# A change to a kernel

A Trainium2 kernel in raw Bass. Each change is traced through the code before it is run; then its result is given, and at the end why.

## The inputs

From the reference program:

~~~python
kernel_name = 'mk_gps_d2_gnn_r8_ede1a0'
~~~

The reference program's inputs, by name, type and shape:

~~~text
x: float32 [384, 1024]
src: int32 [12288]
dst: int32 [12288]
edge_type_5: int32 [12288]
L0_gnn_edge_type_weights: float32 [4]
L0_gnn_wq: float32 [1024, 1024]
L0_gnn_bq: float32 [1024]
L0_gnn_wk: float32 [1024, 1024]
L0_gnn_bk: float32 [1024]
L0_gnn_wv: float32 [1024, 1024]
L0_gnn_bv: float32 [1024]
L0_gnn_wiq: float32 [1024, 1024]
L0_gnn_biq: float32 [1024]
L0_gnn_wik: float32 [1024, 1024]
L0_gnn_bik: float32 [1024]
L0_gnn_wiv: float32 [1024, 1024]
L0_gnn_biv: float32 [1024]
L0_gnn_wo: float32 [1024, 1024]
L0_gnn_bo: float32 [1024]
L0_mix_beta: float32 [16]
L0_mix_Wq: float32 [1024, 1024]
L0_mix_bq: float32 [1024]
L0_mix_Wk: float32 [1024, 1024]
L0_mix_bk: float32 [1024]
L0_mix_Wv: float32 [1024, 1024]
L0_mix_bv: float32 [1024]
L0_mix_Wo: float32 [1024, 1024]
L0_mix_bo: float32 [1024]
L0_ffn_wqkv: float32 [24, 1024]
L0_ffn_w1: float32 [8, 704, 1024]
L0_ffn_w2: float32 [8, 1024, 352]
L1_gnn_W: float32 [1024, 1024]
L1_gnn_a: float32 [1, 2048]
L1_mix_W_Q: float32 [1024, 1024]
L1_mix_W_K: float32 [1024, 1024]
L1_mix_W_V: float32 [1024, 1024]
L1_mix_W_fc: float32 [1024, 1024]
L1_mix_gamma: float32 [1024]
L1_mix_beta: float32 [1024]
L1_ffn_centroids: float32 [8, 1024]
L1_ffn_w1: float32 [8, 1024, 512]
L1_ffn_b1: float32 [8, 512]
L1_ffn_w2: float32 [8, 512, 1024]
L1_ffn_b2: float32 [8, 1024]
L1_ffn_gamma: float32 [8, 1024]
L1_ffn_beta: float32 [8, 1024]
~~~

## The kernel

This version passes the check below. Parts that the changes do not touch are left out, as marked.

~~~python
from contextlib import ExitStack
import numpy as np
import concourse.bass as bass
from concourse import mybir
F32 = mybir.dt.float32
F16 = mybir.dt.float16
BF16 = mybir.dt.bfloat16
I32 = mybir.dt.int32
U32 = mybir.dt.uint32
ALU = mybir.AluOpType
ACT = mybir.ActivationFunctionType
AX = mybir.AxisListType
P = 128
N = 384
NB = N // P
D = 1024
KB = D // P
# ... lines 18 to 21 left out
GT_ = 8
# ... lines 23 to 26 left out
NE = 8
F1 = 512
FB1 = F1 // P
SLOTS = 8
EPS = 1e-5
# ... lines 32 to 34 left out
CH_O = CH_B + 24
CH_L1 = CH_O + 16
CH_F1 = CH_L1 + 40
CHUNKS = CH_F1 + 64
UPW = 2 * 2 * F0
CAP = 128
LAST = F0 - 2 * P
ROUNDS = NB - 1
HC = CAP // 2
# ... lines 44 to 51 left out
C_GAM = 112
C_BET = 176
C_EW = 240
NCOLS = 244
TP0 = 2 * NB
T_A = TP0
T_B = T_A + 48
T_O = T_B + 16
T_LN2 = T_O
# ... lines 61 to 66 stand in the diff
PR_NUM = PR_KV + 8
EW, GL, G2, ZE, EL, AF = range(1, 7)
MIXED, ALBC, AFF = range(1, 4)
DIAG, CETS = range(1, 3)
class RouteSems:
    def __init__(self, sem, tag):
        self.assigned = sem(tag + "assigned")
        self.ranked = sem(tag + "ranked")
        self.flagged = sem(tag + "flagged")
        self.slots = sem(tag + "slots")
        self.listed = sem(tag + "listed")
        self.rows_known = sem(tag + "rows_known")
# ... lines 79 to 82 left out
class PassSems:
    def __init__(self, sem, tag, kind, over):
        self.gathered = sem(tag + "gathered")
        self.weights = over and sem(tag + "weights")
        self.xt_ready = sem(tag + "xt_ready")
        self.xt_done = sem(tag + "xt_done")
# ... lines 89 to 100 left out
        self.eng, self.sem, self.n, self.off = eng, sem, 0, 0
# ... lines 102 to 110 left out
def program(nc, x, stream, c32, c16, cols_d, edges_d, erows_d, up0_d, dn0_d, wqkv_d, cent_d,
            bo_g, bo_m, a_lr, gam_d, bet_d, b2_d,
            xs, ys, yo, keys_d, w_lo, w_hi, n_lo, n_hi, out):
    with ExitStack() as ctx:
        def sb(name, shape, dt=F32):
            return ctx.enter_context(nc.sbuf_tensor(name, shape, dt))
        def sem(name):
            return ctx.enter_context(nc.semaphore(name))
        ring = sb("ring", [P, SLOTS, 1024])
        xr = sb("xr", [P, NB, D])
        xn = sb("xn", [P, NB, D])
        xnT = sb("xnT", [P, KB, N])
        Y = sb("Y", [P, 6, KB * N])
        G = sb("G", [P, 9216])
        mask = sb("mask", [P, NB, N])
        CT = sb("CT", [P, NB, N])
        rows = sb("rows", [P, 2, D])
        k32 = sb("k32", [P, c32.shape[1]])
        k16 = sb("k16", [P, c16.shape[1]], F16)
        cols = sb("cols", [P, NCOLS])
        scale = sb("scale", [P, 64])
# ... lines 132 to 148 left out
        cent = sb("cent", [P, KB, NE])
# ... lines 150 to 152 left out
        mv = sb("mv", [P, NB, 2])
        ve = sb("ve", [P, NB])
# ... lines 155 to 157 left out
        rstd = sb("rstd", [P, NB])
# ... lines 159 to 165 left out
        bank = [ctx.enter_context(nc.psum_tensor(f"bank{i}", [P, 512], F32)) for i in range(8)]
        ident = k32[:, 0:128]
        bdx = k32[:, 128:258]
        bd = k32[:, 128:256]
        later = k32[:, 258:386]
        ones = k32[:, 386:514]
        iota8 = k32[:, 514:538].rearrange("p (b e) -> p b e", b=NB)
        ebase = k32[:, 538:562]
        beyond = k32[:, 562:563]
        same = k32[:, 563:691]
        hbase = k32[:, 691:715]
        iota = k16[:, 0:384]
# ... lines 178 to 183 stand in the diff
            return Y[:, s, :].rearrange("p (k n) -> p k n", k=KB)
        def YN(s):
            return Y[:, s, :].rearrange("p (b d) -> p b d", b=NB)
        landed = [sem(f"landed{r}") for r in range(SLOTS)]
        chunk_used = sem("chunk_used")
# ... lines 189 to 193 left out
        dn_in = sem("dn_in")
        dn_last = sem("dn_last")
        xs_stored = sem("xs_stored")
        back_in = [sem(f"back_in{b}") for b in range(NB)]
        R0, R1 = RouteSems(sem, "r0_"), RouteSems(sem, "r1_")
        M0, M1s = PassSems(sem, "m0_", 0, False), PassSems(sem, "m1_", 1, False)
        O0, O1 = PassSems(sem, "o0_", 0, True), PassSems(sem, "o1_", 1, True)
        l1_rows_in = sem("l1_rows_in")
        b2_in = sem("b2_in")
        ostep = [sem("o0_step"), sem("o1_step")]
        dstep = sem("dstep")
        astep = sem("astep")
        gstep = sem("gstep")
        var_ready = sem("var_ready")
# ... lines 208 to 210 left out
        pe_output = sem("pe_output")
        pe_input = sem("pe_input")
        xn_ready = sem("xn_ready")
# ... lines 214 to 244 left out
        block_done = sem("block_done")
# ... lines 246 to 249 left out
        product_taken = sem("product_taken")
        zf_done = sem("zf_done")
        xh_ready = sem("xh_ready")
# ... lines 253 to 263 left out
        S = G[:, 0:4 * NB * N].rearrange("p (u b n) -> p u b n", u=4, b=NB)
        PT = G[:, 4608:4608 + 4 * NB * N].rearrange("p (u b n) -> p u b n", u=4, b=NB)
        XgT = [Y[:, a, o:o + 1024].rearrange("p (k n) -> p k n", k=KB) for a, o in ((0, 0), (2, 1024))]
        Xg = Y[:, 0, 1024:2048]
# ... lines 268 to 270 left out
        hT = Y[:, 1, 1920:2432].rearrange("p (f n) -> p f n", f=4)
        ringf = ring[:].rearrange("p r n -> p (r n)")
        dnb = Y[0:LAST, 2, 0:1024]
        dnb_over = G[0:LAST, 8192:9216]
        slot = Y[:, 5, 0:1536].bitcast(F16).rearrange("p (b e n) -> p b e n", b=NB, e=NE)
# ... lines 276 to 281 stand in the diff
        CET = G[:, 1040:1040 + NB * N].rearrange("p (b n) -> p b n", b=NB)
        eT = G[:, 2304:2304 + NB * N].rearrange("p (b n) -> p b n", b=NB)
        dg = G[:, 3456:3456 + NB * P].rearrange("p (b n) -> p b n", b=NB)
        rden = Y[:, 3, 0:2 * N].rearrange("p (q n) -> p q n", q=2)
        rsm = G[:, 3860:3860 + NB]
        rsi = G[:, 3864:3864 + NB]
        a_l = Y[:, 5, 0:1024]
        a_r = Y[:, 5, 1024:2048]
        prod = Y[:, 5, 2048:3072]
        b2row = Y[:, 5, 2048:3072]
# ... lines 292 to 301 stand in the diff
        def _(sp):
            for b in range(NB):
                sp.dma_start(xr[:, b, :], x[b * P:(b + 1) * P, :]).then_inc(x_in[b], 16)
            def load(r, c):
                sp.dma_start(ring[:, r, :], stream[c]).then_inc(landed[r], 16)
# ... lines 307 to 314 left out
            def load_keys(layer):
                for q in range(2):
                    sp.dma_start(rows[:, q, :].rearrange("p (t n) -> p t n", t=GT_),
                                 keys_d[bass.ds((layer + HG * q) * GT_, GT_), :].unsqueeze(0)
                                 .to_broadcast([P, GT_, P])).then_inc(key_rows_in, 16)
            def next_chunk(g, r):
                sp.wait_ge(chunk_used, 8 * g - 7 + r)
                load(r, 8 * g + r)
# ... lines 323 to 337 left out
            def load_dn(e):
                sp.dma_start(ringf[:, 6144:8192].rearrange("p (k n) -> p k n", k=2),
                             dn0_d[e, 0:2 * P, :].rearrange("(k p) n -> p k n", p=P)).then_inc(dn_in, 16)
                sp.dma_start(dnb, dn0_d[e, 2 * P:F0, :]).then_inc(dn_in, 16)
            for j in range(4):
                sp.wait_ge(chunk_used, CH_L1 - 8 + ((j + 1) * UPW - 1) // 1024 + 1)
                load_up(0, j)
            sp.wait_ge(chunk_used, CH_L1)
# ... lines 346 to 350 left out
            def next_up(e):
                for j in range(4):
                    sp.wait_ge(M0.up_used, 4 * e - 3 + j)
                    load_up(e, j)
            next_up(1)
            with sp.Fori(2, NE) as e:
                next_up(e)
                sp.wait_ge(M0.dn_used, e - 1)
                load_dn(e - 1)
            sp.wait_ge(M0.up_used, 4 * NE)
            for b in range(NB):
                sp.wait_ge(back_in[b], 32)
            for r in range(6):
                load(r, CH_L1 + r)
# ... lines 365 to 377 stand in the diff
                    sp.wait_ge(quarter_in[r], 16 * NE + 32 * i)
                sp.dma_start(w2_of[i][r], stream[CH_F1 + 16 * i + 8 + r]).then_inc(quarter_in[r % 4], 16)
            def load_b2(i):
# ... lines 381 to 400 stand in the diff
                    sp.wait_ge(M1s.up_used, 4 * i - 7 + j)
                    for r in (j, 4 + j):
                        load_w1(i, r)
            for i in range(1, PAIRS):
                if i < PAIRS - 1:
                    for j in range(4):
                        sp.wait_ge(M1s.dn_used, 4 * i - 3 + j)
# ... lines 408 to 411 left out
                sp.wait_ge(M1s.y_done, i)
# ... lines 413 to 418 left out
        def _(pool):
# ... lines 420 to 463 left out
            pool.wait_ge(xn_ready, NB)
            for b in range(NB):
                pool.tensor_tensor(xr[:, b, :], xr[:, b, :], rows[:, 0, :], ALU.add).then_inc(bias_added, 1)
            pool.wait_ge(bias_added, NB)
            pool.dma_start(rows[:, 0, :], gam_d.to_broadcast([P, D])).then_inc(l1_rows_in, 16)
            pool.dma_start(rows[:, 1, :], bet_d.to_broadcast([P, D])).then_inc(l1_rows_in, 16)
            def gather(dst, src, col, done):
# ... lines 471 to 483 stand in the diff
                for b in range(NB):
                    for c in range(choices):
                        gather(back[:, c * NB + b, :], ys, 8 + c * NB + b, back_in[b])
            def overflow(R, S, kind, choices, rounds, last):
                for v in range(rounds * NE):
# ... lines 489 to 491 left out
                    if kind == 0:
                        for j in range(4):
                            pool.dma_start(G[:, j * UPW:(j + 1) * UPW], up0_d[e, j]).then_inc(S.weights, 16)
# ... lines 495 to 498 left out
                    else:
                        for r in range(SLOTS):
                            c = CH_F1 + 16 * (e // 2) + 8 * (r // 4) + 4 * (e % 2) + r % 4
                            pool.dma_start(G[:, r * 1024:(r + 1) * 1024], stream[c]).then_inc(S.weights, 16)
                        pool.dma_start(b2row, b2_d[e].to_broadcast([P, D])).then_inc(S.weights, 16)
# ... lines 504 to 527 left out
        def _(act):
# ... lines 529 to 534 left out
            def store_block(src, b):
                act.dma_start(xs[b * P:(b + 1) * P, :], src[:, b, :]).then_inc(xs_stored, 16)
            def seed(n, b=0, z=NB):
                act.wait_ge(var_ready, n + 1)
                act.activation(lnv[:, b:z], ve[:, b:z], ACT.Sqrt).then_inc(rstd_seed, 1)
            def evict_block(first, b):
                for i in range(2):
                    act.wait_ge(tp_ready, first + 2 * b + i + 1)
                    act.activation(xnT[:, 4 * i:4 * i + 4, b * P:(b + 1) * P],
                                   bank[i][:].rearrange("p (k n) -> p k n", k=4), ACT.Copy).then_inc(t_evicted, 1)
# ... lines 545 to 560 left out
            def evict_T(layer, m):
                if isinstance(layer, int):
                    dst = Y[:, layer, m * N:(m + 1) * N]
                    sc = scale[:, layer * 8 + m:layer * 8 + m + 1]
                    bi = sbias[:, layer * 8 + m:layer * 8 + m + 1]
                else:
                    dst = Y[:, bass.ds(layer, 1), m * N:(m + 1) * N].rearrange("p a n -> p (a n)")
# ... lines 568 to 592 left out
            with act.Fori(0, 2) as j:
                for m in range(KB):
                    act.wait_ge(chunk_used, CH_B + 8 * j + m + 1)
                    act.activation(Y[:, bass.ds(j, 1), m * N:(m + 1) * N].rearrange("p a n -> p (a n)"),
                                   bank[m % 2][:, 0:N], ACT.Identity,
                                   bias=sbias[:, bass.ds(j * 8 + 48 + m, 1)],
                                   scale=scale[:, bass.ds(j * 8 + 48 + m, 1)]).then_inc(t_evicted, 1)
# ... lines 600 to 643 left out
            def rows_T(S, v, kind, e, buf=0):
                for i in range(2):
# ... lines 646 to 649 left out
                    else:
                        for k in range(4):
                            g = 8 * e + 4 * i + k
                            last = act.activation(XgT[buf][:, 4 * i + k, :], bank[i][:, k * P:(k + 1) * P], ACT.Identity,
                                                  scale=cols[:, bass.ds(g + C_GAM, 1)],
                                                  bias=cols[:, bass.ds(g + C_BET, 1)])
                    last.then_inc(S.xt_done, 1)
            def act_hidden(S, v, kind, e):
# ... lines 658 to 660 left out
                else:
                    act.wait_ge(S.ht_ready, v + 1)
                    for f in range(FB1):
                        last = act.activation(hT[:, f, :], bank[4][:, f * P:(f + 1) * P], ACT.Relu,
                                              bias=cols[:, bass.ds(4 * e + C_B1 + f, 1)])
                    last.then_inc(S.ht_done, 1)
            def output(S, v, kind, rows_out, free):
# ... lines 668 to 675 left out
                act.dma_start(rows_out[bass.ds(v * CAP, CAP), :], Yb).then_inc(S.y_stored, 16)
            def act_experts(S):
# ... lines 678 to 688 left out
                with act.Fori(1, NE // 2 - 1) as i:
                    for q in range(2):
                        turn(2 * i + q, q)
                turn(NE - 2, 0)
                turn(NE - 1, 1, last=True)
                output(S, NE - 1, 0, ys, True)
            def pair_rows_T(i):
# ... lines 696 to 707 stand in the diff
                for f in range(FB1):
                    for a in range(2):
                        g = C_B1 + 4 * (2 * i + a) + f
                        last = act.activation(hT[:, f, a * HC:(a + 1) * HC],
                                              bank[4][:, f * P + a * HC:f * P + (a + 1) * HC], ACT.Relu,
                                              bias=cols[:, g:g + 1])
                last.then_inc(M1s.ht_done, 1)
# ... lines 715 to 743 left out
            for half in range(2):
                act.wait_ge(chunk_used, CH_L1 + 16 + 4 * half + 4)
# ... lines 746 to 748 left out
                                   ACT.Copy).then_inc(hkv_done, 1)
            act.wait_ge(act_input, EL)
            act.activation(Y[:, 5, :], Y[:, 5, :], ACT.Exp).then_inc(act_output, 1)
# ... lines 752 to 769 stand in the diff
            act_overflow(R1, O1, 1, 1, ROUNDS1)
        @block.tensor
        def _(pe):
            def turn_block(base, normed_before, b):
                pe.wait_ge(xn_ready, normed_before + b + 1)
                for i in range(2):
                    pe.wait_ge(t_evicted, base + 2 * b + i - 1)
                    for k in range(4):
                        last = pe.transpose(bank[i][:, k * P:(k + 1) * P],
                                            xn[:, b, (4 * i + k) * P:(4 * i + k + 1) * P], ident)
                    last.then_inc(tp_ready, 1)
            def logits(base, W, n, b):
                pe.wait_ge(t_evicted, base + 2 * b + 2)
                for k in range(KB):
                    last = pe.matmul(bank[2][:, b * n:(b + 1) * n], xtok(k, b), W[:, k, :],
# ... lines 785 to 796 stand in the diff
                        last.then_inc(chunk_used, 1)
                if b < NB - 1 and stop:
                    last.then_inc(block_done, 1)
            def chunk_T(r, rhs, free, arrived, to):
                pe.wait_ge(landed[r], arrived)
# ... lines 802 to 805 left out
                last.then_inc(chunk_used, 1)
            def chunk_N(r, lhs, k0, half, arrived, start, stop, before=None):
                pe.wait_ge(landed[r], arrived)
                for k in range(2):
                    for b in range(NB):
                        if before:
                            before(k, b)
                        last = pe.matmul(bank[2 + 3 * half + b][:], lhs(k0 + k, b),
                                         ring[:, r, k * 512:(k + 1) * 512],
                                         start=(start and k == 0), stop=(stop and k == 1), skip_group_check=True)
                last.then_inc(chunk_used, 1)
            def layer_N(g, lhs, arrived, wait_half):
# ... lines 818 to 822 left out
            def tok(area):
                v = YT(area)
                return lambda k, b: v[:, k, b * P:(b + 1) * P]
            def xtok(k, b):
                return xnT[:, k, b * P:(b + 1) * P]
            def first_keys():
                pe.wait_ge(edges_ready, 2)
                for g in range(2):
                    for t in range(GT_):
                        dst = bank[4 + 2 * g + t // 4][:, (t % 4) * P:(t % 4 + 1) * P]
# ... lines 833 to 930 left out
            arrived = 16 * (CH_O // 8 + 2)
            pe.wait_ge(biases_and_gates_in, 64)
            for b in range(NB):
# ... lines 934 to 937 left out
                if b:
                    if b == 1:
                        pe.wait_ge(x1_done, NB)
                    logits(T_LN2, wqkv, 3 * NE, b - 1)
# ... lines 942 to 955 stand in the diff
                    pe.wait_ge(R.slots, e + 1 if turns == NE else min(e, 1) + 1)
                    for b in range(NB):
                        last = pe.matmul(bank[3 if e == 0 else 4][:, e:e + 1], of(b, e), token[:, b:b + 1],
# ... lines 959 to 961 left out
            def turn_rows(S, v, first=False):
                pe.wait_ge(S.gathered, 16 * v + 16)
                if not first:
                    pe.wait_ge(S.xt_done, 2 * v)
                for i in range(2):
# ... lines 967 to 969 left out
                    last.then_inc(S.xt_ready, 1)
            def up(S, v, kind, W, arrived, buf=0):
                pe.wait_ge(S.xt_done, 2 * v + 2)
# ... lines 973 to 1076 left out
            def arr(g):
                return lambda r: 16 * (CH_L1 // 8 + g + 1)
# ... lines 1079 to 1102 left out
            for a in range(8):
                if a == 0:
                    pe.wait_ge(product_taken, 1)
                if a >= 2:
                    pe.wait_ge(product_taken, PR_KV + a - 1)
# ... lines 1108 to 1111 left out
            def attend(a):
                pe.wait_ge(t_evicted, T_Q + a + 1)
                if a < 2:
                    pe.wait_ge(product_taken, PR_KV)
                else:
                    pe.wait_ge(product_taken, PR_NUM + a - 1)
# ... lines 1118 to 1120 left out
            for m in range(KB):
                if m == 0:
                    pe.wait_ge(product_taken, PR_NUM)
                chunk_T(m, lambda k: xnT[:, k, :], T_Q + m - 1, arr(3)(m), m % 2)
# ... lines 1125 to 1153 stand in the diff
                                             XgT[i % 2][:, 2 * j + k, a * HC:(a + 1) * HC], w1_of[i][4 * a + j][:, k * 512:(k + 1) * 512],
                                             start=(j == 0 and k == 0), stop=(j == 3 and k == 1),
                                             skip_group_check=True)
                    last.then_inc(M1s.up_used, 1)
            def down_pair(i):
                pe.wait_ge(M1s.ht_done, i + 1)
                if i:
                    pe.wait_ge(M1s.y_done, i)
                for kk in range(2):
                    for half in range(2):
                        j = 2 * kk + half
                        pe.wait_ge(quarter_in[j], 16 * NE + 32 * i + 32)
                        for k in range(2):
                            for a in range(2):
                                last = pe.matmul(bank[5 + half][a * HC:(a + 1) * HC, :],
                                                 hT[:, 2 * kk + k, a * HC:(a + 1) * HC],
                                                 w2_of[i][4 * a + j][:, k * 512:(k + 1) * 512],
# ... lines 1171 to 1189 stand in the diff
                    down_pair(i - 1)
                if i + 2 < PAIRS:
                    turn_pair_rows(i + 2)
                turn_hidden(M1s, i, 1)
# ... lines 1194 to 1196 left out
        def _(v):
            step = Chain(v, dstep)
            tt, ts, stt = v.tensor_tensor, v.tensor_scalar, v.scalar_tensor_tensor
            def half_stats(src, b, half):
                return v.bn_stats(st[:, b, 6 * half:6 * half + 6], src[:, b, half * 512:(half + 1) * 512])
            def aggregate(b):
# ... lines 1203 to 1208 stand in the diff
                if z == b + 1:
                    step(stt(nwt[:, b:z], rs0[:, b:z], rs0[:, b:z], ve[:, b:z], ALU.mult, ALU.mult))
                else:
                    step(tt(nwt[:, b:z], rs0[:, b:z], rs0[:, b:z], ALU.mult))
                    step(tt(nwt[:, b:z], nwt[:, b:z], ve[:, b:z], ALU.mult))
                step(ts(nwt[:, b:z], nwt[:, b:z], -0.5, 1.5, ALU.mult, ALU.add))
                step(tt(rstd[:, b:z], rs0[:, b:z], nwt[:, b:z], ALU.mult))
            def rstds(n, src, waits=None):
                for b in range(NB):
                    if waits:
                        waits(b)
                    half_stats(src, b, 0)
                    step(half_stats(src, b, 1))
                    aggregate(b)
                rstd_of(n)
# ... lines 1224 to 1226 left out
            def normalise(dst, src, done):
                for b in range(NB):
                    normalise_block(dst, src, b, done)
            rstds(0, xr, lambda b: v.wait_ge(x_in[b], 16))
# ... lines 1231 to 1256 left out
            def dedup(layer, q):
# ... lines 1258 to 1270 left out
                g8 = bass.ds(group * 8, GT_)
# ... lines 1272 to 1325 left out
            def read_scores(g):
# ... lines 1327 to 1329 left out
                for a in range(2):
# ... lines 1331 to 1333 left out
                    v.tensor_tensor_reduce(out=S[:, u, b, :], in0=bank[2 * (g % 2) + a][:, 0:N], in1=mask[:, b, :],
                                           scale=-1.0, scalar=3e38, op0=ALU.add, op1=ALU.min,
# ... lines 1336 to 1380 left out
            def small(a, n):
                return w[:, a:a + n]
# ... lines 1383 to 1393 left out
            m1, m2, i1, dlt = small(3, 3), small(6, 3), small(9, 3), small(0, 3)
            eq = small(96, 24)
            eq3 = eq.rearrange("p (b e) -> p b e", b=NB)
            oh1 = small(120, 24).rearrange("p (b e) -> p b e", b=NB)
            oh2 = small(144, 24).rearrange("p (b e) -> p b e", b=NB)
            def bc(t, n=NE):
                return t.unsqueeze(2).to_broadcast([P, NB, n])
            def first_max(l3, mx, dst, i1=i1):
                step(v.tensor_reduce(mx, l3, AX.X, ALU.max))
# ... lines 1403 to 1410 stand in the diff
            dest, kept, sc, sco = small(768, 6), small(774, 6), small(780, 6), small(786, 6)
            cmax = small(792, 1)
            def b3(t):
# ... lines 1414 to 1431 stand in the diff
                    for e in range(1, NE):
                        one_hot_slots(e, posm).then_inc(R.slots, 1)
                else:
                    half_slots(2, NE).then_inc(R.slots, 1)
                v.wait_ge(R.listed, 2)
                n = NE if R is R0 else PAIRS
                v.tensor_copy(idx[:, 1:n], bank[4][:, 1:n]).then_inc(R.rows_known, 1)
                step(ts(cmax, cmax, float(cap), None, ALU.is_gt))
                layer = 0 if R is R0 else 1
                v.tensor_copy(flag[:, layer:layer + 1], cmax).then_inc(R.flagged, 1)
            def rows_back(oh, rows_, c, score, out_):
                step(tt(b3(ohk), oh, b3(inr), ALU.mult))
                step(tt(t24, ohk, rows_, ALU.mult))
                step(v.tensor_reduce(kept[:, 3 * c:3 * c + 3], b3(ohk), AX.X, ALU.add))
                step(v.tensor_reduce(dest[:, 3 * c:3 * c + 3], b3(t24), AX.X, ALU.add))
# ... lines 1447 to 1453 stand in the diff
                step(ts(inr, rank, float(cap), None, ALU.is_lt))
                for c in range(len(ohs)):
                    rows_back(ohs[c], rowid, c, ss[c], sc)
# ... lines 1457 to 1477 left out
                last.then_inc(S.y_done, 1)
            def v_experts():
                with v.Fori(0, NE) as e:
# ... lines 1481 to 1493 stand in the diff
                chain = Chain(v, ostep[layer])
                ohs, ss = [oh1, oh2][:choices], [m1, m2][:choices]
                with v.If(over > 0):
# ... lines 1497 to 1532 left out
                    for m in range(n):
# ... lines 1534 to 1536 left out
                        stt(xr[:, b, :], Xg, sco[:, m:m + 1], xr[:, b, :], ALU.mult, ALU.add).then_inc(S.turn, 1)
                    v.wait_ge(S.turn, rounds * NE + n + 1)
            v.wait_ge(pe_output, MIXED)
# ... lines 1540 to 1546 left out
            tt(pr3, pr3, m24.unsqueeze(2).to_broadcast([P, 24, NE]), ALU.subtract).then_inc(act_input, 1)
# ... lines 1548 to 1552 left out
            step(v.tensor_reduce(l24, pr3, AX.X, ALU.add))
            step(v.reciprocal(s24, s24))
            step(tt(lg, l24, s24, ALU.mult))
# ... lines 1556 to 1562 stand in the diff
            step(ts(m1, dlt, 1.0, None, ALU.add))
            step(v.reciprocal(m1, m1))
            step(tt(m2, dlt, m1, ALU.mult))
            scores(R0, [oh1, oh2], [m1, m2], CAP, ebase)
# ... lines 1567 to 1608 left out
            for half in range(2):
                for b in range(NB):
                    v.wait_ge(product_ready, 3 * half + b + 1)
                    ts(t_[:, b, half * 512:(half + 1) * 512], bank[2 + 3 * half + b][:], rsi[:, b:b + 1], None,
                       ALU.mult).then_inc(product_taken, 1)
            v.wait_ge(product_taken, PR_KV)
            ts(Y[:, 5, :], Y[:, 4, :], 0.0, None, ALU.min).then_inc(act_input, 1)
            for a in range(8):
                v.wait_ge(product_ready, PR_KV + a + 1)
                tt(kvbd[:, a, :], bank[a % 2][:, 0:P], bd, ALU.mult)
                ts(ksbd[:, a, :], bd, bank[a % 2][:, P:P + 1], None, ALU.mult).then_inc(product_taken, 1)
# ... lines 1620 to 1622 left out
            step(stt(xf, Y[:, 5, :], -1.0, xf, ALU.add, ALU.add))
            for a in range(8):
                v.wait_ge(product_ready, PR_NUM + a + 1)
                r_ = rden[:, a % 2, :]
# ... lines 1627 to 1665 stand in the diff
            step(v.tensor_reduce(m1, gat3, AX.X, ALU.add))
            scores(R1, [oh1], [m1], HC, hbase)
            v_pairs()
            v.wait_ge(feats_added, NB)
            v_overflow(R1, O1, 1, 1, 1, HC, ROUNDS1, 40)
            for b in range(NB):
                v.wait_ge(back_in[b], 48)
                stt(xr[:, b, :], back[:, b, :], sc[:, b:b + 1], xr[:, b, :], ALU.mult, ALU.add).then_inc(y_ready, 1)
# ... lines 1674 to 1682 left out
def weight_stream(I):
# ... lines 1684 to 1694 left out
    stream = np.concatenate(parts)
    assert stream.shape[0] == CHUNKS
    return stream
def constants():
    f = np.float32
    part, col = np.arange(P)[:, None], np.arange(P)[None, :]
    ident = (part == col).astype(f)
    bd = (part // DH == col // DH).astype(f)
    headcol = (part // DH == np.arange(2)[None, :]).astype(f)
    later = (col > part).astype(f)
    iota8 = np.tile(np.arange(NE, dtype=f) + 100, (P, NB))
    beyond = (TABLE + part).astype(f)
    same = later + f(2.0 ** -8)
# ... lines 1708 to 1714 stand in the diff
    from concourse.bass_utils import run_bass_kernel_spmd as run
    I = {k: np.asarray(a) for k, a in inputs.items()}
    c32, c16 = constants()
    def col(a, m=KB):
        return a.reshape(m, P).T
    cols = np.concatenate(
# ... lines 1721 to 1750 left out
~~~

## The check

Each version is built for the chip and then run in the instruction-level simulator with its race detector on. The run must end, and the outputs must be finite and agree with the reference within bounds. A version can fail by a data race, a semaphore race, a deadlock, NaN or inf, wrong values, a read of memory that it has not written, or a refusal by the build. The simulator fills memory that was never written with NaN and refuses most reads of bytes that still belong to an earlier tile.

## Change 1, to the kernel above

~~~diff
--- before.py
+++ after.py
@@ -61,6 +61,7 @@
 T_LN3 = T_LN2 + 2 * NB
 T_Q = T_LN3 + 2 * NB
 T_FE = T_Q + 8
+D_FC = NB - 1
 N_K = 2 * NB
 N_V = N_K + 2 * NB
 PR_KV = 2 * NB
@@ -178,6 +179,8 @@
         id16 = k16[:, 384:512]
         id384 = k16[:, 512:640]
         token = k16[:, 640:643]
+        later16 = k16[:, 644:772]
+        ones16 = k16[:, 772:900]
         def pair_banks(i):
             return ((0, 1), (3, 7))[i % 2]
         def YT(s):
@@ -276,6 +279,7 @@
         hslot = Y[:, 5, 0:768].bitcast(F16).rearrange("p (b e n) -> p b e n", b=NB, e=NE)
         back = Y[:, 3:5, :].rearrange("p a (c d) -> p (a c) d", c=NB)
         w = Y[:, 1, :]
+        A16 = w[:, 800:812].bitcast(F16).rearrange("p (b e) -> p b e", b=NB)
         kvbd = G[:, 0:1024].rearrange("p (a c) -> p a c", a=8)
         ksbd = G[:, 7776:8800].rearrange("p (a c) -> p a c", a=8)
         V1 = G[:, 4608:4608 + NB * 1040].rearrange("p (b a c) -> p b a c", b=NB, a=8)
@@ -292,10 +296,12 @@
         def thirds(t):
             return [t[:, i * 1024:(i + 1) * 1024] for i in range(3)]
         flat = [t[:].rearrange("p a n -> p (a n)") for t in (mask, CT, xnT)]
-        w1_even = [ring[:, r, :] for r in range(SLOTS)]
-        w2_even = [G[:, r * 1024:(r + 1) * 1024] for r in range(SLOTS)]
-        w1_odd = thirds(Y[:, 4, :]) + [flat[0][:, 0:1024], flat[1][:, 0:1024]] + thirds(flat[2])
-        w2_odd = thirds(Y[:, 3, :]) + [rows[:, 0, :], rows[:, 1, :], Y[:, 5, 1024:2048]] + thirds(Y[:, 2, :])[0::2]
+        g8 = [G[:, r * 1024:(r + 1) * 1024] for r in range(9)]
+        w1_even = thirds(Y[:, 4, :]) + [flat[0][:, 0:1024], flat[1][:, 0:1024], Y[:, 5, 1024:2048], g8[1], g8[2]]
+        w2_even = g8[3:7] + [rows[:, 1, :], g8[0], g8[7], rows[:, 0, :]]
+        w1_odd = [ring[:, r, :] for r in range(SLOTS)]
+        w2_odd = thirds(Y[:, 3, :]) + thirds(flat[2]) + thirds(Y[:, 2, :])[0::2]
+        Xgs = [Xg, g8[8]]
         w1_of, w2_of = [w1_even, w1_odd] * 2, [w2_even, w2_odd] * 2
         block = ctx.enter_context(nc.Block())
         @block.sync
@@ -365,13 +371,14 @@
             sp.wait_ge(M0.dn_used, NE - 1)
             for r in range(6, 8):
                 load(r, CH_L1 + r)
-            with sp.Fori(CH_L1 // 8 + 1, CH_F1 // 8 + 1) as g:
+            with sp.Fori(CH_L1 // 8 + 1, CH_F1 // 8 - 1) as g:
                 for r in range(SLOTS):
-                    sp.wait_ge(chunk_used, 8 * g - 7 + r)
-                    load(r, 8 * g + r)
+                    next_chunk(g, r)
+            def load_first_w1(r):
+                sp.dma_start(w1_of[0][r], stream[CH_F1 + r]).then_inc(dn_in, 16)
             def load_w1(i, r):
-                if i:
-                    sp.wait_ge(landed[r], 16 * (CH_F1 // 8 + i))
+                if i > 1:
+                    sp.wait_ge(landed[r], 16 * (CH_F1 // 8 + i - 1))
                 sp.dma_start(w1_of[i][r], stream[CH_F1 + 16 * i + r]).then_inc(landed[r], 16)
             def load_w2(i, r):
                 if i and r < 4:
@@ -381,20 +388,29 @@
                 for a in range(2):
                     sp.dma_start(b2row[a * HC:(a + 1) * HC, :], b2_d[2 * i + a].to_broadcast([HC, D]))\
                         .then_inc(b2_in, 16)
+            for r in range(SLOTS):
+                next_chunk(CH_F1 // 8 - 1, r)
+                if r == 3:
+                    sp.wait_ge(product_taken, PR_NUM + 1)
+                if r >= 3:
+                    for n in range(2 * r - 6, 2 * r - 4):
+                        if n < SLOTS:
+                            load_first_w1(n)
+                        else:
+                            load_w2(0, n - SLOTS)
+            for r in range(2, 5):
+                load_w2(0, r)
             sp.wait_ge(product_taken, PR_NUM + 8)
-            for r in range(SLOTS):
+            for r in range(5, 7):
                 load_w2(0, r)
             load_b2(0)
-            for r in range(5):
+            for r in range(SLOTS):
+                sp.wait_ge(chunk_used, CH_F1 - 7 + r)
                 load_w1(1, r)
             sp.wait_ge(xn_ready, 4 * NB)
-            for r in range(6):
-                load_w2(1, r)
-            sp.wait_ge(pe_output, AFF)
-            for r in range(5, 8):
-                load_w1(1, r)
-            sp.wait_ge(xs_stored, 96)
-            for r in range(6, 8):
+            load_w2(0, 7)
+            sp.wait_ge(M1s.gathered, 32)
+            for r in range(SLOTS):
                 load_w2(1, r)
             for i in range(2, PAIRS):
                 for j in range(4):
@@ -471,13 +487,15 @@
                 pool.indirect_dma_start(dst, None, src, bass.IndirectOffsetOnAxis(ap=idx[:, col:col + 1], axis=0))\
                     .then_inc(done, 16)
             def experts(R, S, turns):
+                places = [Xg] if S is M0 else Xgs
+                n = len(places)
                 for e in range(turns):
                     pool.wait_ge(R.rows_known, 1 if e == 0 else 2)
                     if e == 0:
                         pool.wait_ge(xs_stored, 48 if S is M0 else 96)
-                    else:
-                        pool.wait_ge(S.xt_ready, 2 * e)
-                    gather(Xg, xs, e, S.gathered)
+                    elif e >= n:
+                        pool.wait_ge(S.xt_ready, 2 * (e - n + 1))
+                    gather(places[e % n], xs, e, S.gathered)
             def give_back(R, S, choices, turns):
                 pool.wait_ge(R.dest_known, 1)
                 pool.wait_ge(S.y_stored, 16 * turns)
@@ -696,12 +714,10 @@
                 for h in range(2):
                     act.wait_ge(M1s.xt_ready, 2 * i + h + 1)
                     for k in range(4):
-                        for a in range(2):
-                            g = 8 * (2 * i + a) + 4 * h + k
-                            last = act.activation(XgT[i % 2][:, 4 * h + k, a * HC:(a + 1) * HC],
-                                                  bank[pair_banks(i)[h]][:, k * P + a * HC:k * P + (a + 1) * HC], ACT.Identity,
-                                                  scale=cols[:, C_GAM + g:C_GAM + g + 1],
-                                                  bias=cols[:, C_BET + g:C_BET + g + 1])
+                        g = 16 * i + 4 * h + k
+                        last = act.activation(XgT[i % 2][:, 4 * h + k, 0:HC], bank[pair_banks(i)[h]][:, k * P:k * P + HC],
+                                              ACT.Identity, scale=cols[:, C_GAM + g:C_GAM + g + 1],
+                                              bias=cols[:, C_BET + g:C_BET + g + 1])
                     last.then_inc(M1s.xt_done, 1)
             def pair_hidden(i):
                 act.wait_ge(M1s.ht_ready, i + 1)
@@ -752,18 +768,21 @@
             for m in range(KB):
                 act.wait_ge(chunk_used, CH_L1 + 24 + m + 1)
                 act.activation(YT(1)[:, m, :], bank[m % 2][:, 0:N], ACT.Sigmoid).then_inc(t_evicted, 1)
-            for n, b in ((7, 0), (8, 0), (9, 1)):
-                seed(n, b, b + 1)
-            evict_block(TP0 + 4 * NB, 0)
-            seed(10, 1, 2)
-            evict_block(TP0 + 4 * NB, 1)
-            seed(11, 2, 3)
-            seed(12, 2, 3)
-            evict_block(TP0 + 4 * NB, 2)
-            seed(13)
-            for b in range(NB):
+            def three_seeds(b):
+                for n in range(7 + 3 * b, 10 + 3 * b):
+                    seed(n, b, b + 1)
+            def store_features(b):
                 act.wait_ge(xh_ready, b + 1)
                 store_block(YN(2), b)
+            three_seeds(0)
+            store_features(0)
+            evict_block(TP0 + 4 * NB, 0)
+            three_seeds(1)
+            store_features(1)
+            evict_block(TP0 + 4 * NB, 1)
+            three_seeds(2)
+            evict_block(TP0 + 4 * NB, 2)
+            store_features(2)
             act.wait_ge(act_input, AF)
             act.activation(w[:, 24:48], w[:, 216:240], ACT.Sigmoid).then_inc(act_output, 1)
             act_pairs()
@@ -785,12 +804,12 @@
                                      start=(k == 0), stop=(k == KB - 1))
                 if b == NB - 1:
                     last.then_inc(pe_output, 1)
-            def block_rows(b, slots, lhs, arrived, start, stop):
+            def block_rows(b, slots, lhs, arrived, start, stop, half=1):
                 for r in slots:
                     if b == 0:
                         pe.wait_ge(landed[r], arrived)
                     for k in range(2):
-                        last = pe.matmul(bank[5 + b][:], lhs(2 * (r % 4) + k, b), ring[:, r, k * 512:(k + 1) * 512],
+                        last = pe.matmul(bank[2 + 3 * half + b][:], lhs(2 * (r % 4) + k, b), ring[:, r, k * 512:(k + 1) * 512],
                                          start=(start and r == slots[0] and k == 0),
                                          stop=(stop and r == slots[-1] and k == 1), skip_group_check=True)
                     if b == NB - 1:
@@ -942,14 +961,13 @@
             turn_block(T_LN2, NB, NB - 1)
             logits(T_LN2, wqkv, 3 * NE, NB - 1)
             def rank_rows(R):
-                A = w[:, 168:192].rearrange("p (b e) -> p b e", b=NB)
                 pe.wait_ge(R.assigned, 1)
                 for b in range(NB):
                     for a in range(b + 1):
-                        pe.matmul(bank[2][:, 96 + b * 8:96 + b * 8 + 8], later if a == b else ones, A[:, a, :],
+                        pe.matmul(bank[2][:, 96 + b * 8:96 + b * 8 + 8], later16 if a == b else ones16, A16[:, a, :],
                                   start=(a == 0), stop=(a == b))
                 for a in range(NB):
-                    last = pe.matmul(bank[2][:, 120:128], ones, A[:, a, :], start=(a == 0), stop=(a == NB - 1))
+                    last = pe.matmul(bank[2][:, 120:128], ones16, A16[:, a, :], start=(a == 0), stop=(a == NB - 1))
                 last.then_inc(R.ranked, 1)
             def list_rows(R, turns, of):
                 for e in range(turns):
@@ -1125,29 +1143,56 @@
                 if m:
                     attend(m - 1)
             attend(7)
-            def fc_first(k, b):
-                if k == 0 and b == 2:
-                    pe.wait_ge(product_taken, PR_NUM + 7)
-            for kk in range(4):
-                if kk == 3:
-                    pe.wait_ge(product_taken, PR_NUM + 8)
-                chunk_N(kk, tok(2), 2 * kk, 0, arr(4)(kk), kk == 0, kk == 3, fc_first if kk == 0 else None)
-            for b in range(NB):
-                block_rows(b, range(4, 8), tok(2), arr(4)(4), True, True)
-            for b in range(NB):
+            def attended(k):
+                return tok(2)(k, 0)
+            def fc_first_block(half):
+                for r in range(4 * half, 4 * half + 4):
+                    pe.wait_ge(landed[r], arr(4)(r))
+                    if half == 0:
+                        pe.wait_ge(product_taken, PR_NUM + 2 * r + 2)
+                    for k in range(2):
+                        last = pe.matmul(bank[2 + 3 * half][:], attended(2 * (r % 4) + k), ring[:, r, k * 512:(k + 1) * 512],
+                                         start=(r % 4 == 0 and k == 0), stop=(r % 4 == 3 and k == 1))
+                last.then_inc(block_done, 1)
+            def fc_block(b, half):
+                block_rows(b, range(4 * half, 4 * half + 4), tok(2), 0, True, True, half)
+            for half in range(2):
+                fc_first_block(half)
+            for half in range(2):
+                fc_block(1, half)
+            turn_block(T_FE, 3 * NB, 0)
+            fc_block(2, 0)
+            pe.wait_ge(zf_done, 2)
+            logits(T_FE, cent, NE, 0)
+            fc_block(2, 1)
+            for b in range(1, NB):
                 turn_block(T_FE, 3 * NB, b)
-                if b == 0:
-                    pe.wait_ge(zf_done, NB)
                 logits(T_FE, cent, NE, b)
             rank_rows(R1)
             list_rows(R1, PAIRS, lambda b, i: hslot[:, b, 2 * i:2 * i + 2, :].rearrange("p e n -> p (e n)"))
+            def turn_pair_rows(i):
+                pe.wait_ge(M1s.gathered, 16 * i + 16)
+                if i == 1:
+                    pe.wait_ge(R1.rows_known, 2)
+                if i >= 2:
+                    pe.wait_ge(M1s.xt_done, 4 * i - 4)
+                for h in range(2):
+                    for k in range(4):
+                        last = pe.transpose(bank[pair_banks(i)[h]][:, k * P:(k + 1) * P],
+                                            Xgs[i % 2][:, (4 * h + k) * P:(4 * h + k + 1) * P], ident)
+                    last.then_inc(M1s.xt_ready, 1)
             def up_pair(i):
-                pe.wait_ge(M1s.xt_done, 2 * i + 2)
+                pe.wait_ge(M1s.xt_done, 4 * i + 4)
                 if i:
                     pe.wait_ge(M1s.h_ready, i)
                 for j in range(4):
-                    for r in (j, 4 + j):
-                        pe.wait_ge(landed[r], 16 * (CH_F1 // 8 + i + 1))
+                    if i == 0 and j == 2:
+                        turn_pair_rows(1)
+                    if i:
+                        for r in (j, 4 + j):
+                            pe.wait_ge(landed[r], 16 * (CH_F1 // 8 + i))
+                    elif j == 0:
+                        pe.wait_ge(dn_in, 32 * (NE - 1) + 16 * SLOTS)
                     for k in range(2):
                         for a in range(2):
                             last = pe.matmul(bank[2][a * HC:(a + 1) * HC, :],
@@ -1171,19 +1216,7 @@
                                                  start=(kk == 0 and k == 0), stop=(kk == 1 and k == 1),
                                                  skip_group_check=True)
                         last.then_inc(M1s.dn_used, 1)
-            def turn_pair_rows(i):
-                pe.wait_ge(M1s.gathered, 16 * i + 16)
-                if i == 1:
-                    pe.wait_ge(R1.rows_known, 2)
-                if i >= 2:
-                    pe.wait_ge(M1s.xt_done, 2 * i - 2)
-                for h in range(2):
-                    for k in range(4):
-                        last = pe.transpose(bank[pair_banks(i)[h]][:, k * P:(k + 1) * P],
-                                            Xg[:, (4 * h + k) * P:(4 * h + k + 1) * P], ident)
-                    last.then_inc(M1s.xt_ready, 1)
             turn_pair_rows(0)
-            turn_pair_rows(1)
             for i in range(PAIRS):
                 up_pair(i)
                 if i:
@@ -1203,6 +1236,8 @@
                 step(v.bn_aggr(mv[:, b, :], st[:, b, :]))
             def rstd_of(n, b=0, z=NB):
                 ts(ve[:, b:z], mv[:, b:z, 1], EPS, None, ALU.add).then_inc(var_ready, 1)
+                rstd_from(n, b, z)
+            def rstd_from(n, b, z):
                 v.wait_ge(var_ready, n + 1)
                 v.wait_ge(rstd_seed, n + 1)
                 step(v.reciprocal(rs0[:, b:z], lnv[:, b:z]))
@@ -1403,8 +1438,7 @@
                 step(tt(eq3, l3, bc(mx), ALU.is_equal))
                 step(stt(eq, eq, -100.0, k32[:, 514:538], ALU.mult, ALU.add))
                 step(v.tensor_reduce(i1, eq3, AX.X, ALU.min))
-                step(ts(i1, i1, 100.0, None, ALU.add))
-                step(tt(dst, iota8, bc(i1), ALU.is_equal))
+                step(stt(dst, iota8, -100.0, bc(i1), ALU.add, ALU.is_equal))
             A3 = small(168, 24).rearrange("p (b e) -> p b e", b=NB)
             rank, posm, posr, rowid = small(600, 24), small(624, 24), small(648, 24), small(672, 24)
             inr, ohk, t24 = small(696, 24), small(720, 24), small(744, 24)
@@ -1414,18 +1448,17 @@
                 return t.rearrange("p (b e) -> p b e", b=NB)
             def one_hot_slots(e, where):
                 for b in range(NB):
-                    last = ts(slot[:, b, e, :], iota[:, 0:CAP], where[:, b * 8 + e:b * 8 + e + 1], None, ALU.is_equal)
+                    last = ts(slot[:, b, e, :], iota[:, 1:CAP + 1], where[:, b * 8 + e:b * 8 + e + 1], None, ALU.is_equal)
                 return last
             def route(R, cap):
                 v.wait_ge(R.ranked, 1)
-                v.tensor_reduce(cmax, bank[2][:, 120:128], AX.X, ALU.max)
-                step(v.tensor_copy(rank, bank[2][:, 96:120]))
-                step(stt(posm, rank, 1.0, small(168, 24), ALU.add, ALU.mult))
-                step(ts(posm, posm, -1.0, None, ALU.add))
+                step(stt(posm, bank[2][:, 96:120], 1.0, small(168, 24), ALU.add, ALU.mult))
                 if R is R0:
                     one_hot_slots(0, posm).then_inc(R.slots, 1)
                 else:
                     half_slots(0, 2).then_inc(R.slots, 1)
+                v.tensor_copy(rank, bank[2][:, 96:120])
+                v.tensor_reduce(cmax, bank[2][:, 120:128], AX.X, ALU.max)
                 v.wait_ge(R.listed, 1)
                 v.tensor_copy(idx[:, 0:1], bank[3][:, 0:1]).then_inc(R.rows_known, 1)
                 if R is R0:
@@ -1447,7 +1480,7 @@
                 step(tt(out_[:, 3 * c:3 * c + 3], kept[:, 3 * c:3 * c + 3], score, ALU.mult))
             def half_slots(a, z):
                 return tt(hslot[:, :, a:z, :],
-                          iota[:, 0:HC].unsqueeze(1).unsqueeze(1).to_broadcast([P, NB, z - a, HC]),
+                          iota[:, 1:HC + 1].unsqueeze(1).unsqueeze(1).to_broadcast([P, NB, z - a, HC]),
                           b3(posm)[:, :, a:z].unsqueeze(3).to_broadcast([P, NB, z - a, HC]), ALU.is_equal)
             def scores(R, ohs, ss, cap, base):
                 step(tt(rowid, rank, base, ALU.add))
@@ -1481,13 +1514,26 @@
                     step.enter(e, 1)
                     v_hidden(M0, e, 0, step)
                     step.leave(NE)
+            def v_rows_T(i):
+                for h in range(2):
+                    v.wait_ge(M1s.xt_ready, 2 * i + h + 1)
+                    for k in range(4):
+                        g = 16 * i + 8 + 4 * h + k
+                        last = ts(XgT[i % 2][:, 4 * h + k, HC:P], bank[pair_banks(i)[h]][:, k * P + HC:(k + 1) * P],
+                                  cols[:, C_GAM + g:C_GAM + g + 1], cols[:, C_BET + g:C_BET + g + 1], ALU.mult, ALU.add)
+                    last.then_inc(M1s.xt_done, 1)
             def v_pairs():
                 def b2_arrived(i):
                     v.wait_ge(b2_in, 32 * i + 32)
+                for i in range(2):
+                    v_rows_T(i)
                 v_hidden(M1s, 0, 1, step)
+                v_rows_T(2)
                 for i in range(1, PAIRS):
                     v_hidden(M1s, i, 1, step)
                     v_output(M1s, i - 1, b2_arrived, i > 1)
+                    if i == 1:
+                        v_rows_T(3)
                 v_output(M1s, PAIRS - 1, b2_arrived, True)
             def v_overflow(R, S, kind, layer, choices, cap, rounds, over_col):
                 over = v.value_load(flag[0:1, layer:layer + 1])
@@ -1556,7 +1602,8 @@
             first_max(lg3, m1, oh1)
             step(stt(lg3, oh1, -3e38, lg3, ALU.mult, ALU.add))
             first_max(lg3, m2, oh2)
-            tt(A3, oh1, oh2, ALU.add).then_inc(R0.assigned, 1)
+            tt(A16, oh1, oh2, ALU.add).then_inc(R0.assigned, 1)
+            step(tt(A3, oh1, oh2, ALU.add))
             tt(dlt, m2, m1, ALU.subtract).then_inc(act_input, 1)
             route(R0, CAP)
             v.wait_ge(act_output, G2)
@@ -1627,39 +1674,39 @@
                 step(ts(r_, bank[5 + 2 * (a % 2)][:, 0:N], 1e-8, None, ALU.add))
                 step(v.reciprocal(r_, r_))
                 tt(YT(2)[:, a, :], bank[4 + 2 * (a % 2)][:, 0:N], r_, ALU.mult).then_inc(product_taken, 1)
-            z3 = YN(3)
-            v.wait_ge(chunk_used, CH_L1 + 32 + 4)
-            for b in range(NB):
-                tt(z3[:, b, 0:512], bank[2 + b][:], xn[:, b, 0:512], ALU.add).then_inc(zf_done, 1)
-            for b in range(NB):
-                v.wait_ge(zf_done, b + 1)
-                half_stats(z3, b, 0)
-            for b in range(NB):
-                if b < NB - 1:
-                    v.wait_ge(block_done, NB + b)
-                else:
-                    v.wait_ge(chunk_used, CH_L1 + 40)
-                tt(z3[:, b, 512:1024], bank[5 + b][:], xn[:, b, 512:1024], ALU.add).then_inc(zf_done, 1)
-                v.wait_ge(zf_done, NB + b + 1)
-                step(half_stats(z3, b, 1))
+            z3, xh = YN(3), YN(2)
+            for b in range(NB):
+                for half in range(2):
+                    if b < NB - 1:
+                        v.wait_ge(block_done, D_FC + 2 * b + half + 1)
+                    else:
+                        v.wait_ge(chunk_used, CH_L1 + 36 + 4 * half)
+                    o = slice(half * 512, (half + 1) * 512)
+                    tt(z3[:, b, o], bank[2 + 3 * half + b][:], xn[:, b, o], ALU.add).then_inc(zf_done, 1)
+                    v.wait_ge(zf_done, 2 * b + half + 1)
+                    step(half_stats(z3, b, half))
                 aggregate(b)
-                rstd_of(7 + 2 * b, b, b + 1)
+                ts(ve[:, b:b + 1], mv[:, b:b + 1, 1], EPS, None, ALU.add).then_inc(var_ready, 1)
                 step(stt(z3[:, b, :], z3[:, b, :], mv[:, b, 0:1], rows[:, 0, :], ALU.subtract, ALU.mult))
+                rstd_from(7 + 3 * b, b, b + 1)
                 step(stt(xr[:, b, :], z3[:, b, :], rstd[:, b:b + 1], xr[:, b, :], ALU.mult, ALU.add))
                 half_stats(xr, b, 0)
                 step(half_stats(xr, b, 1))
                 aggregate(b)
-                rstd_of(8 + 2 * b, b, b + 1)
+                rstd_of(8 + 3 * b, b, b + 1)
                 normalise_block(xn, xr, b, xn_ready)
-            v.wait_ge(xn_ready, 4 * NB)
-            rstds(13, xn)
-            normalise(YN(2), xn, xh_ready)
+                step(stt(ve[:, b:b + 1], rstd[:, b:b + 1], rstd[:, b:b + 1], mv[:, b, 1:2], ALU.mult, ALU.mult))
+                ts(ve[:, b:b + 1], ve[:, b:b + 1], EPS, None, ALU.add).then_inc(var_ready, 1)
+                rstd_from(9 + 3 * b, b, b + 1)
+                v.wait_ge(xn_ready, 3 * NB + b + 1)
+                ts(xh[:, b, :], xn[:, b, :], rstd[:, b:b + 1], None, ALU.mult).then_inc(xh_ready, 1)
             v.wait_ge(pe_output, AFF)
             v.tensor_copy(small(216, 24), bank[2][:, 0:24]).then_inc(act_input, 1)
             v.wait_ge(act_input, AF)
             aff = small(216, 24).rearrange("p (b e) -> p b e", b=NB)
             first_max(aff, small(204, 3), oh1)
-            v.tensor_copy(A3, oh1).then_inc(R1.assigned, 1)
+            v.tensor_copy(A16, oh1).then_inc(R1.assigned, 1)
+            step(v.tensor_copy(A3, oh1))
             route(R1, HC)
             v.wait_ge(act_output, AF)
             step(tt(gat, small(120, 24), small(24, 24), ALU.mult))
@@ -1708,7 +1755,8 @@
     ebase = np.tile(np.arange(NE, dtype=f) * CAP, (P, NB))
     c32 = np.concatenate([ident, bd, headcol, later, np.ones((P, P), f), iota8, ebase, beyond, same, ebase / 2], 1)
     token = np.arange(N).reshape(NB, P).T
-    c16 = np.concatenate([np.tile(np.arange(N), (P, 1)), ident, ident * N, token], 1).astype(np.float16)
+    c16 = np.concatenate([np.tile(np.arange(N), (P, 1)), ident, ident * N, token, np.zeros((P, 1)), later,
+                          np.ones((P, P))], 1).astype(np.float16)
     return c32, c16
 def kernel(**inputs):
     import concourse.bacc as bacc
~~~

### Trace

1. The diff, in order.
- Constants: `D_FC = 2`; views `later16`, `ones16` at k16 columns 644:900; `A16` over w[800:812] as fp16.
- Weight places: pair weights move among Y, mask, CT, xnT, rows, G and ring; `Xgs = [Xg, g8[8]]`, with `g8[8]` = G[8192:9216].
- SP: last ring group split out, first w1 loads on `dn_in`, `load_w2(1, r)` behind `M1s.gathered` 32.
- Pool: gathers alternate two places and wait on `xt_ready` one turn later.
- ACT: only the first 64 columns of a pair's rows; seeds 7 to 15; stores interleaved.
- PE: fp16 ranking, the fc product by block and half, `turn_pair_rows` moved, `xt_done` counts doubled.
- DVE: per-block norms, `v_rows_T`, slots compared with 1-based iota, rank copied later.
- Host: c16 gains a zero column, `later`, ones.

2. Constants. c16 was 384+128+128+3 = 643 columns; the zero makes 644, so `later` is 644:772 and ones 772:900. Both views match. 0/1 fp16 operands accumulate exactly in fp32 PSUM. `A16` is 12 words = 24 halves, beyond `cmax` at 792. Other users of w[800:812] may lie in left-out lines. k16 grows by 514 bytes; the total cannot be formed from the printed lines.

3. Ranking. `posm` is now (rank+1)*A, and the comparison uses iota 1..128 (1..64 for halves). An unchosen token has 0 and matches nothing, as -1 did before. `first_max` compares iota8-100 with i1: the same one-hot. `rank` and `cmax` are written without a step after the first slots increment. Are they complete before `scores` and the `cmax` compare? `R.listed` 2 follows the last `R.slots`, which DVE posts after both writes, so that wait covers them. PE's list products go to banks 3 and 4, not bank 2, while DVE reads bank 2.

4. The fc product. `block_done` stands at 2 before it. `fc_first_block` makes 3 and 4, `fc_block(1, ·)` 5 and 6. DVE waits `D_FC + 2 * b + half + 1` = 3, 4, 5, 6. Block 2 adds four to `chunk_used` per half, to CH_L1+36 and +40, matching its waits. The half 0 product writes bank 2; half 1 writes bank 5 after `product_taken` PR_NUM+8 at r=3, so the attend reads are over. `logits(T_FE, cent, NE, 0)` overwrites bank 2 after `zf_done` 2, when DVE has read it.

5. Can the interleaving deadlock? DVE block 0 needs seeds 7, 8, 9 and `block_done` 4, both available. `xn_ready` 10 releases PE's turn; ACT stores block 0 after `xh_ready` 1, then evicts; PE proceeds to `fc_block(2, 1)`. DVE block 1 needs only block_done 6, posted earlier. Block 2 waits for chunk_used +40, which needs the eviction of block 0. No cycle. The third seed uses var*rstd²+EPS, the variance of xn, whose mean is zero; values hold.

6. SP loads. At r=3 SP waits for PR_NUM+1, so the kv products are over and Y4 and V1 (G[4608:7728]) are no longer read by the printed code. g8[0] and g8[7], overlapping kvbd and ksbd, wait for PR_NUM+8. rows[0] waits for `xn_ready` 12, after its last printed read. rows[1] is filled early; its reader is in left-out lines. `dn_in` ends at 32*7+16*8, exactly the count PE waits for. Ring loads for pair 1 wait for chunk_used CH_F1-7+r; PE then waits `landed` 16*(CH_F1/8+1). Consistent.

7. `xt_done` now comes from ACT and DVE. Pair 0 waits for 4: ACT's pair 1 cannot contribute, as `turn_pair_rows(1)` runs inside `up_pair(0)` after that wait. Pair 1 waits for 8: could ACT's pair 2 stand in for DVE's pair 1? `up_pair(1)` follows `turn_hidden(M1s, 0, 1)`, which uses the result of `v_hidden(M1s, 0, 1, step)`, placed after `v_rows_T(1)`. The missing DVE part is therefore already done. `v_rows_T(2)` and `v_rows_T(3)` likewise precede the `v_hidden` that the next `up_pair` needs.

8. The gathers. For M1s, n = 2:
`elif e >= n: pool.wait_ge(S.xt_ready, 2 * (e - n + 1))`
`gather(places[e % n], xs, e, S.gathered)`.
Trip e=0 waits for rows_known 1 and xs_stored 96. Trip e=1 waits only for rows_known 2. Does anything behind rows_known 2 need gather 0 complete? That increment comes from DVE's `tensor_copy(idx[:, 1:n], ...)` after `R.listed` 2, from PE's list products after `R.slots`. None of these waits on `gathered`. `turn_pair_rows(0)` comes later on PE. So gathers 0 and 1 can be in flight together, both adding 16 to the one semaphore.

9. The consumer is `pe.wait_ge(M1s.gathered, 16 * i + 16)`, for i=0 a wait for 16. Each DMA posts sixteen single increments from independent engines. Some of gather 1's can fill the sixteen while an engine of gather 0 has not landed, and PE then transposes `Xgs[0]` = Xg with rows missing. The Trainium skill (DMA: Bandwidth & Descriptors) states this hazard for two DMAs in flight on one semaphore, and states that a shared queue does not order completions. Before the change e=1 waited for `xt_ready` 2, which followed PE's wait for gather 0.

10. Middle and last trips. Gather 2 waits for `xt_ready` 2, posted once pair 0 is transposed; gather 1 need not be complete, and PE's wait for 32 can be met by a mix of gathers 1 and 2. Gather 3 waits for xt_ready 4, after PE saw 32, but gather 2 may still be in flight: the wait for 48 has the same flaw. SP's `M1s.gathered` 32 before `load_w2(1, r)` also takes mixed increments. The two destinations are separate, so overwriting is not the trouble; the shared count is.

11. Do other shared counts share the flaw? `b2_in`, `xs_stored` and `dn_in` are waited for at the full total of what is in flight. `load_w1` waits on `landed[r]`, and the later pairs' w2 loads on `quarter_in`, before adding again. Only `gathered` is waited for at a partial total.

12. Weighing. Counts, banks, placements and arithmetic close as far as printed. The double-buffered gather leaves waits for 16, 32 and 48 that increments of different DMAs can meet. That is met first at pair 0 and depends on nothing left out. The resulting early read of Xg is the consequence; the report is expected on the semaphore itself. Forecast: a semaphore race on `m1_gathered`.

Verdict before the run: it fails with a semaphore race (chance of passing: 10 in 100).

### Result

The version failed with a data race.

~~~text
RaceCondition: Single-core race (core 0)
WRITE(Y) without proper synchronization with prior op READ(Y) which is PE instruction #1632, but this WRITE is only synchronized with PE instructions through #1623.
Prior Instruction I-5255 :  PE Matmult out=[dt.float32@bank6_set:[[512, 128], [1, 512]]] in=[dt.float32@ring_set+4096:[[8192, 128], [1, 512]], dt.float32@Y_set+6272:[[18432, 128], [1, 128]]] start_tensor_calc=True stop_tensor_calc=False tile_size=(128, 128) tile_position=(0, 0) 
Current Instruction I-7309 : DVE TensorScalarPtr wait:S[xn_ready]>=10 out=[dt.float32@Y_set+6144:[[18432, 128], [1, 1024]]] in=[dt.float32@xn_set:[[3072, 128], [1, 1024]], dt.float32@rstd_set:[[3, 128], [1, 1]]] op0=AluOpType.mult reverse0=False op1=AluOpType.bypass reverse1=False apply_transpose=False is_tensor_scalar_addr=False is_scalar_tensor_tensor=False is_tensor_tensor_scan=False negate_second_output=False  update:S[xh_ready]++1
~~~

## Trying a fix

DVE #7309 writes `xh[:, 0, :]`, Y offset 6144, area 2 columns 0:1024. PE #1632, into bank6 from 6272, is `fc_block(1, 1)` reading `YT(2)`, k=0, b=1. DVE is ordered through PE #1623 only: `block_done` 4 and `xn_ready` cover neither blocks 1 nor 2. The moved per-block write to `YN(2)` set this off. Waiting would deadlock: ACT stores block 0 before the eviction `fc_block(2, 1)` needs. A dead destination suffices: z3's own block. Steps 8 to 10's `gathered` flaw also stands. Furthermore, contrary to step 7, DVE's pair-2 `xt_done` increments are unordered with ACT's pair-1 increments, so `up_pair(1)` can count the wrong ones. Both need separate counters; M0's finished ones, at 128 and 16, serve.

~~~diff
--- before.py
+++ after.py
@@ -410,5 +410,6 @@
             sp.wait_ge(xn_ready, 4 * NB)
             load_w2(0, 7)
-            sp.wait_ge(M1s.gathered, 32)
+            sp.wait_ge(M1s.gathered, 16)
+            sp.wait_ge(M0.gathered, 16 * NE + 16)
             for r in range(SLOTS):
                 load_w2(1, r)
@@ -496,5 +497,5 @@
                     elif e >= n:
                         pool.wait_ge(S.xt_ready, 2 * (e - n + 1))
-                    gather(places[e % n], xs, e, S.gathered)
+                    gather(places[e % n], xs, e, S.gathered if e % n == 0 else M0.gathered)
             def give_back(R, S, choices, turns):
                 pool.wait_ge(R.dest_known, 1)
@@ -774,5 +775,5 @@
             def store_features(b):
                 act.wait_ge(xh_ready, b + 1)
-                store_block(YN(2), b)
+                store_block(YN(3), b)
             three_seeds(0)
             store_features(0)
@@ -1172,9 +1173,13 @@
             list_rows(R1, PAIRS, lambda b, i: hslot[:, b, 2 * i:2 * i + 2, :].rearrange("p e n -> p (e n)"))
             def turn_pair_rows(i):
-                pe.wait_ge(M1s.gathered, 16 * i + 16)
+                if i % 2:
+                    pe.wait_ge(M0.gathered, 16 * NE + 16 * (i // 2) + 16)
+                else:
+                    pe.wait_ge(M1s.gathered, 16 * (i // 2) + 16)
                 if i == 1:
                     pe.wait_ge(R1.rows_known, 2)
                 if i >= 2:
-                    pe.wait_ge(M1s.xt_done, 4 * i - 4)
+                    pe.wait_ge(M1s.xt_done, 2 * i - 2)
+                    pe.wait_ge(M0.xt_done, 2 * NE + 2 * i - 2)
                 for h in range(2):
                     for k in range(4):
@@ -1183,5 +1188,6 @@
                     last.then_inc(M1s.xt_ready, 1)
             def up_pair(i):
-                pe.wait_ge(M1s.xt_done, 4 * i + 4)
+                pe.wait_ge(M1s.xt_done, 2 * i + 2)
+                pe.wait_ge(M0.xt_done, 2 * NE + 2 * i + 2)
                 if i:
                     pe.wait_ge(M1s.h_ready, i)
@@ -1522,5 +1528,5 @@
                         last = ts(XgT[i % 2][:, 4 * h + k, HC:P], bank[pair_banks(i)[h]][:, k * P + HC:(k + 1) * P],
                                   cols[:, C_GAM + g:C_GAM + g + 1], cols[:, C_BET + g:C_BET + g + 1], ALU.mult, ALU.add)
-                    last.then_inc(M1s.xt_done, 1)
+                    last.then_inc(M0.xt_done, 1)
             def v_pairs():
                 def b2_arrived(i):
@@ -1675,5 +1681,5 @@
                 step(v.reciprocal(r_, r_))
                 tt(YT(2)[:, a, :], bank[4 + 2 * (a % 2)][:, 0:N], r_, ALU.mult).then_inc(product_taken, 1)
-            z3, xh = YN(3), YN(2)
+            z3, xh = YN(3), YN(3)
             for b in range(NB):
                 for half in range(2):
~~~

Each z3 block is dead once its update of xr has finished, so `xh` can replace it without touching PE's operand. Area 3 is refilled only after the stores and gather 0. Every gather and row count now has an ordered producer; M0's bases follow from eight earlier turns. No space or semaphore is added. The risks are unseen uses of area 3 or M0's counters, ACT's left-out pair schedule, and another placement race that the first stop hid. Chance of passing: 71 in 100.

The patched version failed with a data race.

~~~text
PsumBankConflict: PSUM bank conflict (core 0): Activation READ(bank0) and the earlier DVE READ(bank0) both use PSUM bank 0, partitions 0-31, and nothing orders them: the earlier instruction is DVE instruction #840 and engine Activation is only synchronized with DVE instructions through #823. Two engines may not access one 2048-byte PSUM bank within the same 32-partition quadrant at the same time, reads included and whether or not their bytes overlap (here partitions 0-127 on DVE and 0-127 on Activation): the bank is one single-ported RAM per partition and the hardware does not arbitrate. On trn2 the NEFF runs to completion and NRT reports TRAINIUM_NC_ERROR_TYPE_PSUM_COLLISION (NRT_EXEC_COMPLETED_WITH_ERR, code 1004), a colliding read can return corrupted data and a colliding Activation or DVE write is mostly dropped; measured for every pairing of a PE write, an Activation read or write and a DVE read or write in one block, clean across quadrants and across banks. Order the two with a semaphore wait, or put them on different banks. (neuron-cc's scheduler fences such pairs, in a pass c
~~~

### A second try, on top of the first

The first fault is gone, and one that it hid now shows; the first patch left it open. ACT's `pair_rows_T` and DVE's `v_rows_T` both wait only for `M1s.xt_ready` 2*i+h+1, then read columns 0:64 and 64:128 of each transposed block in the same bank. PE's increment orders each after PE and neither after the other, so on bank0 ACT knows DVE through #823 while DVE #840 reads it, most likely at i=0, h=0. The message is cut. Giving DVE half of a pair's rows set this off; banks 1, 3 and 7 share it. ACT must wait for DVE's count of that bank. The reverse order could hang: `v_rows_T(1)` precedes `v_hidden(M1s, 0, 1, step)`, while ACT's pair order is left out.

~~~diff
--- before.py
+++ after.py
@@ -715,4 +715,5 @@
                 for h in range(2):
                     act.wait_ge(M1s.xt_ready, 2 * i + h + 1)
+                    act.wait_ge(M0.xt_done, 2 * NE + 2 * i + h + 1)
                     for k in range(4):
                         g = 16 * i + 4 * h + k
~~~

`M0.xt_done` ends layer 0 at 16, and DVE adds one per bank, so 16+2*i+h+1 marks exactly the bank ACT is about to read. DVE's next use of that bank follows PE's waits for both engines. DVE's turn needs only earlier PE products and, for pair 3, output 0, which precedes PE's third transpose anyway, so no printed cycle appears. Remaining risks are ACT's left-out schedule, an unseen overflow dependency, and a further hidden race. Chance of passing: 73 in 100.

The patched version passed the check.

The run confirms the three mends together: `xh` in area 3, separate counts, and ACT behind DVE on each bank. The patched version was not run on a chip, and no run tested the counter hunks alone. It cures the faults, giving up overlapping ACT and DVE reads of one pair bank. The place of #840 and ACT's pair order were guessed. "PE's third transpose" is false: pair 3 is the fourth, behind `down_pair(0)`, not output 0. DVE's turn also needs `act_output` AF.

## Why change 1 failed

An overwrite must be ordered after every earlier reader of its bytes; the first message and the code give this rule. Formerly `normalise(YN(2), xn, xh_ready)` came after the wait for `chunk_used` CH_L1 + 40, the end of the product.

A chip would be harmed. `logits(T_FE, cent, NE, 0)` waits for evictions that ACT makes after `xh_ready` 1, and `fc_block(2, 1)` follows on PE, so it reads overwritten values on every schedule.

The second rule, from the second message, is that two engines' accesses to one PSUM bank and quadrant need an order, reads included. Before the change ACT alone read the pair's rows.

The trace in hindsight. Step 4 followed banks and counts for the fc product but never its operand `tok(2)`. Step 5 named `xh_ready` 1 but asked only about deadlock and the norm's values; it never looked up the bytes of `xh = YN(2)`, though its own order already proves the overwrite. Step 12's "Counts, banks, placements and arithmetic close as far as printed" was therefore false as to placements, and as to banks: step 7 named both engines that read a pair's rows but never asked whether they read one bank together.

Step 7 also asked only whether DVE's part could be missing from the count of 8, not ACT's, so step 11's "Only `gathered` is waited for at a partial total" is false of `xt_done`, and step 12's sentence is false as to counts too. Step 5's "DVE block 1 needs only block_done 6" leaves out seeds 10 to 12, which ACT gives after it evicts block 0; no cycle follows from them.

The fault of steps 8 to 10 is still sound by the Trainium skill, "DMA: Bandwidth & Descriptors". No run isolates it, as other faults were reported first. The patched version lacks it: even pairs count on `M1s.gathered` and odd pairs on `M0.gathered`, and gather e waits for `xt_ready` of gather e-2.

To carry over. When a whole-tensor pass is split into per-block work interleaved with a product, map each block's destination to flat offsets and compare it with every read of that buffer's old contents that is not ordered before the write, under its other, transposed view too. A block in one layout touches all blocks of the other. When one engine's reads of a PSUM bank are split between two engines, order the two wherever they touch the same 32-partition quadrant of that bank, even where their columns are disjoint.
